# A change to a kernel

A Trainium2 kernel in raw Bass. Each change is traced through the code before it is run; then its result is given, and at the end why.

## The inputs

From the reference program:

~~~python
kernel_name = 'mk_seq_preln_d1_jaxref_r8_be46c2'
~~~

The reference program's inputs, by name, type and shape:

~~~text
L0_attn_x: float32 [16, 256, 128]
L0_attn_ln1_g: float32 [128]
L0_attn_ln1_b: float32 [128]
L0_attn_Wk: float32 [128, 128]
L0_attn_Wv: float32 [128, 128]
L0_attn_Wr: float32 [128, 128]
L0_attn_Wo: float32 [128, 128]
L0_attn_time_decay: float32 [128]
L0_attn_time_first: float32 [128]
L0_attn_mix_k: float32 [128]
L0_attn_mix_v: float32 [128]
L0_attn_mix_r: float32 [128]
L0_attn_ln2_g: float32 [128]
L0_attn_ln2_b: float32 [128]
L0_attn_Wfk: float32 [128, 512]
L0_attn_Wfv: float32 [512, 128]
L0_attn_Wfr: float32 [128, 128]
L0_ffn_w12: float32 [8, 512, 128]
L0_ffn_w3: float32 [8, 128, 256]
L0_ffn_gate_w: float32 [8, 128]
~~~

## The kernel

This version passes the check below. Parts that the changes do not touch are left out, as marked.

~~~python
import concourse.bass as bass
from concourse import mybir
from concourse.alu_op_type import AluOpType as ALU
from contextlib import ExitStack
F32 = mybir.dt.float32
BF16 = mybir.dt.bfloat16
I32 = mybir.dt.int32
U32 = mybir.dt.uint32
ACT = mybir.ActivationFunctionType
B, L, D = 16, 256, 128
P = 128
TOKENS = B * L
TILES = TOKENS // P
TPC = 4
CT = TPC * P
BPC = CT // L
CHUNKS = TILES // TPC
FFN = 4 * D
FB = FFN // P
E, H = 8, 256
LN_EPS = 1e-5
WKV_EPS = 1e-8
VEC = {n: i for i, n in enumerate(
    ["ln1_g", "ln1_b", "mix_k", "mix_v", "mix_r", "ln2_g", "ln2_b", "time_decay", "time_first"])}
WOFF = {}
# ... lines 26 to 29 left out
WCOLS = _at
TOPK = 2
ROW = D + 2
REGION = TOKENS + P
EW = 2 * H + 2 * D
SLOTS = TOKENS * TOPK // P + E
IDLE = E
RESULTS = TOKENS * TOPK
PAIRS = SLOTS // 2
BUFS = 6
NOWHERE = 2 * RESULTS
def build(nc, x_in, w_in, v_in, experts_in, out):
    ctx = ExitStack()
    with ctx:
        def sb(name, shape, dt=F32):
            return ctx.enter_context(nc.sbuf_tensor(name, shape, dt))
        def bank(name):
            return ctx.enter_context(nc.psum_tensor(name, [P, CT], F32))
        def sem(name):
            return ctx.enter_context(nc.semaphore(name))
# ... lines 50 to 78 left out
        sc = sb("sc", [P, TPC, E]); eq = sb("eq", [P, TPC, E])
        low = sb("low", [P, TOPK, TPC]); higher = sb("higher", [P, TOPK, TPC])
        best = sb("best", [P, TOPK, TPC]); hot = sb("hot", [P, TOPK, TPC, E]); both = sb("both", [P, TPC, E], BF16)
        gap = sb("gap", [P, TPC]); egap = sb("egap", [P, TPC])
        esum = sb("esum", [P, TPC]); prob = sb("prob", [P, TPC, TOPK])
        seen = sb("seen", [P, E], BF16); chunk_seen = sb("chunk_seen", [P, E], BF16)
        spot = sb("spot", [P, TPC, E]); spots = sb("spots", [P, TOPK, TPC, E])
        pos_of = [sb(f"pos{n}", [P, TOPK, TPC], U32) for n in range(2)]
        total = sb("total", [P, E]); total_i = sb("total_i", [P, E], I32)
        ntile_i = sb("ntile_i", [P, E], I32); ntile = sb("ntile", [P, E]); cum = sb("cum", [P, E])
        ones_e = sb("ones_e", [P, E]); slot_no = sb("slot_no", [P, SLOTS])
        past = sb("past", [P, SLOTS, E]); past_tiles = sb("past_tiles", [P, SLOTS, E])
        slot_e = sb("slot_e", [P, SLOTS]); slot_first = sb("slot_first", [P, SLOTS])
        slot_row = sb("slot_row", [P, SLOTS], I32); slot_w = sb("slot_w", [P, SLOTS], I32)
        pair_slot = sb("pair_slot", [P, BUFS, PAIRS // BUFS]); used = sb("used", [P, TOPK, BUFS, PAIRS // BUFS])
        rounds_used = sb("rounds_used", [P, TOPK, BUFS]); last_scatter = sb("last_scatter", [P, TOPK, BUFS], I32)
        w_exp = sb("w_exp", [P, E * EW])
        xg = [sb(f"xg{n}", [P, 2, ROW]) for n in range(BUFS)]
        xgT = [sb(f"xgT{n}", [P, 2, P]) for n in range(2)]
        w_up = [sb(f"w_up{n}", [P, 2, 2 * H]) for n in range(2)]
        th = sb("th", [P, 2, H]); gate_h = sb("gate_h", [P, 2, H])
        hid = [sb(f"hid{n}", [P, 2, H // P, P]) for n in range(2)]
        yo = [sb(f"yo{n}", [P, 2, D]) for n in range(BUFS)]
        result_row = [sb(f"result_row{n}", [P, 2], U32) for n in range(BUFS)]
        o_all = sb("o_all", [P, TOPK, TILES, D])
        rows_d = nc.dram_tensor("rows_d", [E * REGION + IDLE * P, ROW], F32, kind="Internal").ap()
        res_d = nc.dram_tensor("res_d", [RESULTS, D], F32, kind="Internal").ap()
        p_up = [ctx.enter_context(nc.psum_tensor(f"p_up{n}", [P, 2, CT], F32)) for n in range(2)]
        p_h = [p_up[0][:, 0, :], p_up[0][:, 1, :]]; p_k = p_up[1][:, 0, :]; p_v = p_up[1][:, 1, :]
        p_tr = bank("p_tr"); p_r = bank("p_r"); p_tok = bank("p_tok"); p_f = bank("p_f")
        names = """x_first x_second x_rest weights_in vecs_in zeroed ident_ready halves ew_ready ew2_ready decay_ready
        ln1_stats ln1_moments ln1_var ln1_rstd z1_ready nm1_ready nm2_ready y1_ready z1_T xn_ready
        r_done k_done v_done exp_done gate_r gate_r1 ekv_ready num_ready den_ready den_eps rden_ready gated_ready rw_ready
        wo_done x2_ready res_ready ln2_stats ln2_moments ln2_var ln2_rstd z2_ready z2_T yn_ready ysum_ready
        rr_done trr_ready fk_done relu_done kk_ready fv_done ffn_ready x3_ready mix_rest_ready w_mixed
        ln3_stats x3_kept ln3_moments ln3_var ln3_rstd xm_ready xm_T xmT_ready scores_done stored
        pads consts scores_in picking both_ready gap_ready egap_ready
        esum_ready prob1 prob2 chunk_seen_ready seen_ready rank_done spot_ready spots_ready pos_ready rows_copied
        labelled order_known
        dispatched idle_filled pad_filled total_done total_int table_steps table_w table_row table_used
        z1_wait_taken y1_wait_taken experts_in
        xg_T xgT_ready up_done tanh_ready gate_h_ready hid_ready down_done
        yo_ready""".split() + [f"o_in{k}_{c}" for k in range(TOPK) for c in range(CHUNKS)]\
            + ["lower_added", "lower_added_pool", "higher_added"]
        names += [f"{n}{b}" for n in ("xg_loaded", "scattered") for b in range(BUFS)]
        S = {n: sem(n) for n in names}
        def W(n):
            a, b = WOFF[n]
            return w_sb[:, a:b]
        def V(n):
            return vec[:, VEC[n]:VEC[n] + 1]
        def is_last(c):
            return isinstance(c, int) and c == CHUNKS - 1
        def after_dispatched(eng, c):
            if not is_last(c):
                after(eng, "dispatched", 16 * TPC * TOPK * c)
        def after(eng, name, count):
            if isinstance(count, int) and count <= 0:
                return
            eng.wait_ge(S[name], count)
        def upto(count):
            return min(count, CHUNKS) if isinstance(count, int) else count
        LN1_GROUPS = [(0, 1), (1, 2), (2, 5), (5, CHUNKS)]
        def after_ln1(eng, c):
            group = [n for n, (first, last) in enumerate(LN1_GROUPS) if not isinstance(c, int) or first <= c < last][-1]
            eng.wait_ge(S["nm1_ready"], group + 1)
        def tiles(c):
            return slice(c * TPC, (c + 1) * TPC)
        def tiles_of(c):
            return bass.ds(c * TPC, TPC)
        block = ctx.enter_context(nc.Block())
        def pipeline(eng, steps):
            lags = [lag for _, lag in steps]
            first, last = min(lags), CHUNKS - 1 + max(lags)
            lo, hi = max(lags) + 1, CHUNKS - 1 + min(lags)
            def turn(i):
                for step, lag in steps:
                    if not isinstance(i, int) or 0 <= i - lag < CHUNKS:
                        step(i - lag)
            for i in range(first, lo):
                turn(i)
            with eng.Fori(lo, hi + 1) as i:
                turn(i)
            for i in range(hi + 1, last + 1):
                turn(i)
        def rounds(eng, steps, first_round):
            lags = [lag for _, lag in steps]
            last_round = (PAIRS - 1 + min(lags) - (BUFS - 1)) // BUFS
            def turn(r, u):
                for step, lag in steps:
                    if not isinstance(r, int) or 0 <= r * BUFS + u - lag < PAIRS:
                        off, place = divmod(u - lag, BUFS)
                        step(r * BUFS + (u - lag), r + off, place)
            for i in range(min(lags), first_round * BUFS):
                turn(i // BUFS, i % BUFS)
            with eng.Fori(first_round, last_round + 1) as r:
                for u in range(BUFS):
                    turn(r, u)
            for i in range((last_round + 1) * BUFS, PAIRS + max(lags)):
                turn(i // BUFS, i % BUFS)
        def fill_pads(eng, experts):
            for e in experts:
                n = eng.value_load(total_i[0:1, e:e + 1], min_val=0, max_val=TOKENS)
                eng.dma_start(rows_d[bass.ds(n + e * REGION, P), :], pad[:, :]).then_inc(S["pad_filled"], 16)
        DVE_CHUNKS = 5
        def add_result(eng, k, c, done):
            eng.wait_ge(S[f"o_in{k}_{c}"], 16)
            eng.tensor_tensor(x_all[:, tiles(c), :], x_all[:, tiles(c), :], o_all[:, k, tiles(c), :],
                              ALU.add).then_inc(S[done], 1)
        @block.sync
        def _(sp):
            sp.dma_start(x_all[:, 0:TPC, :], x_in[:, 0:TPC, :]).then_inc(S["x_first"], 16)
            sp.dma_start(x_all[:, TPC:2 * TPC, :], x_in[:, TPC:2 * TPC, :]).then_inc(S["x_second"], 16)
            sp.dma_start(x_all[:, 2 * TPC:, :], x_in[:, 2 * TPC:, :]).then_inc(S["x_rest"], 16)
            def keep(c):
                after(sp, "x3_ready", c + 1)
                sp.dma_start(x_all[:, tiles_of(c), :], x3[:, :, :]).then_inc(S["x3_kept"], 16)
            pipeline(sp, [(keep, 0)])
            sp.wait_ge(S["total_int"], 1)
            sp.wait_ge(S["pads"], 3)
            fill_pads(sp, range(0, E, 2))
            def first_rows(q):
                return [nc.values_load(slot_row[0:1, bass.ds(q * 2 + n, 1)], engines=(mybir.EngineType.SP,),
                                       min_val=0, max_val=E * REGION + (IDLE - 1) * P) for n in range(2)]
            sp.wait_ge(S["table_row"], 1)
            early = [first_rows(q) for q in range(2)]
            sp.wait_ge(S["pad_filled"], 16 * E)
            sp.wait_ge(S["idle_filled"], 16)
            sp.wait_ge(S["dispatched"], 16 * TILES * TOPK)
            def load(q, r, u):
                first_row = early[q] if isinstance(q, int) and q < len(early) else first_rows(q)
                after(sp, "yo_ready", q - BUFS + 1)
                for n in range(2):
                    sp.dma_start(xg[u][:, n, :], rows_d[bass.ds(first_row[n], P), :]).then_inc(S[f"xg_loaded{u}"], 16)
            rounds(sp, [(load, 0)], 1)
            sp.wait_ge(S["table_used"], 1)
            for k in range(TOPK):
                written = [nc.values_load(last_scatter[0:1, k, u:u + 1], engines=(mybir.EngineType.SP,), min_val=32,
                                          max_val=32 * PAIRS // BUFS) for u in range(BUFS)]
                for u in range(BUFS):
                    sp.wait_ge(S[f"scattered{u}"], written[u])
                res_v = res_d[k * TOKENS:(k + 1) * TOKENS, :].rearrange("(p t) d -> p t d", p=P)
                for c in range(CHUNKS):
                    sp.dma_start(o_all[:, k, tiles(c), :], res_v[:, tiles(c), :]).then_inc(S[f"o_in{k}_{c}"], 16)
        @block.gpsimd
        def _(pool):
            pool.memset(ident[:, :], 0.0).then_inc(S["zeroed"], 1)
            pool.memset(neg_half[:, :, :], -0.5).then_inc(S["halves"], 1)
            pool.memset(xn[:, :, 0:1], 0.0)
            pool.memset(yn[:, :, 0:1], 0.0)
            pool.memset(decay[:, :], 0.0).then_inc(S["zeroed"], 1)
            pool.wait_ge(S["zeroed"], 2)
            pool.affine_select(out=ident[:, :], in_=ident[:, :], compare_op=ALU.not_equal, fill=1.0, base=0,
                               pattern=[[-1, P]], channel_multiplier=1).then_inc(S["ident_ready"], 1)
            pool.memset(ones[:, :], 1.0).then_inc(S["consts"], 1)
            pool.memset(tri[:, :], 1.0).then_inc(S["consts"], 1)
            pool.memset(pad[:, :], 0.0).then_inc(S["pads"], 1)
            pool.wait_ge(S["pads"], 1)
            pool.memset(pad[:, D:D + 1].bitcast(I32), NOWHERE).then_inc(S["pads"], 1)
            pool.memset(ones_e[:, :], 1.0).then_inc(S["consts"], 1)
            pool.wait_ge(S["consts"], 2)
            pool.affine_select(out=tri[:, :], in_=tri[:, :], compare_op=ALU.is_gt, fill=0.0, base=0,
                               pattern=[[1, P]], channel_multiplier=-1).then_inc(S["consts"], 1)
            small = dict(channel_multiplier=0, allow_small_or_imprecise_dtypes=True)
            pool.iota(rev[:, :, :], pattern=[[0, TPC], [-1, E]], base=E, **small).then_inc(S["consts"], 1)
            pool.iota(region[:, :, :], pattern=[[0, TPC], [REGION, E]], base=0, **small).then_inc(S["consts"], 1)
            pool.iota(slot_no[:, :], pattern=[[1, SLOTS]], base=0, **small).then_inc(S["consts"], 1)
            pool.iota(pair_slot[:, :, :], pattern=[[2, BUFS], [2 * BUFS, PAIRS // BUFS]], base=0, **small)\
                .then_inc(S["consts"], 1)
            pool.iota(token_no[:, :], pattern=[[1, TILES]], base=0, channel_multiplier=TILES,
                      allow_small_or_imprecise_dtypes=True).then_inc(S["consts"], 1)
            pool.wait_ge(S["pads"], 2)
            pool.memset(pad[:, D + 1:D + 2], 0.0).then_inc(S["pads"], 1)
            pool.wait_ge(S["halves"], 1)
            def ln1_power(n):
                first, last = LN1_GROUPS[n]
                part = slice(first * TPC, last * TPC)
                pool.wait_ge(S["ln1_var"], last)
                pool.tensor_tensor(rs1[:, :, part], var1[:, :, part], neg_half[:, :, part], ALU.pow).then_inc(S["ln1_rstd"], 1)
                pool.wait_ge(S["ln1_rstd"], n + 1)
                pool.tensor_tensor(nm1[:, :, part], rs1[:, :, part],
                                   neg1[:, part].rearrange("p (o t) -> p o t", o=1).to_broadcast([P, 2, (last - first) * TPC]),
                                   ALU.mult).then_inc(S["nm1_ready"], 1)
            for n in range(len(LN1_GROUPS) - 1):
                ln1_power(n)
            def last_ln1_power(c):
                if isinstance(c, int) and c == 0:
                    ln1_power(len(LN1_GROUPS) - 1)
            def ln2_power(c):
                after(pool, "ln2_var", c + 1)
                after(pool, "z2_ready", c)
                pool.tensor_tensor(rs2[:, :], var2[:, :], neg_half[:, 0, 0:TPC], ALU.pow).then_inc(S["ln2_rstd"], 1)
                after(pool, "ln2_rstd", c + 1)
                pool.tensor_tensor(nm2[:, :], rs2[:, :], neg2[:, :], ALU.mult).then_inc(S["nm2_ready"], 1)
            def add_residual(c):
                after(pool, "x2_ready", c + 1)
                pool.tensor_tensor(x_all[:, tiles_of(c), :], x_all[:, tiles_of(c), :], x2[:, :, :], ALU.add)\
                    .then_inc(S["res_ready"], 1)
            def gate_sums(c):
                after(pool, "gate_r1", c + 1)
                after(pool, "num_ready", c + 1)
                after(pool, "rw_ready", c)
                pool.tensor_tensor(gated[:, :], tr[:, :], num[:, :], ALU.mult).then_inc(S["gated_ready"], 1)
            def add_ffn(c):
                after(pool, "ffn_ready", c + 1)
                after(pool, "res_ready", c + 1)
                after(pool, "x3_kept", 16 * c)
                after(pool, "xm_ready", c)
                pool.tensor_tensor(x3[:, :, :], ffn[:, :].rearrange("p (t d) -> p t d", t=TPC),
                                   x_all[:, tiles_of(c), :], ALU.add).then_inc(S["x3_ready"], 1)
            def shift_sum(c):
                after(pool, "yn_ready", c + 1)
                after(pool, "fk_done", FB * c)
                pool.tensor_tensor(ysum[:, :, :], yn[:, :, 1:L + 1], yn[:, :, 0:L], ALU.add)\
                    .then_inc(S["ysum_ready"], 1)
            def ln3_power(c):
                after(pool, "ln3_var", c + 1)
                after(pool, "xm_ready", c)
                pool.tensor_tensor(rs3[:, :], var3[:, :], neg_half[:, 0, 0:TPC], ALU.pow).then_inc(S["ln3_rstd"], 1)
            def dispatch(c, tiles):
                if 0 in tiles:
                    after(pool, "rows_copied", c + 1)
                    after(pool, "labelled", c + 1)
                    after(pool, "prob2", c + 1)
                    after(pool, "pos_ready", c + 1)
                for t in tiles:
                    for k in range(TOPK):
                        row = pos_of[is_last(c)][:, k, t:t + 1]
                        pool.indirect_dma_start(
                            out=rows_d[:, :], out_offset=bass.IndirectOffsetOnAxis(ap=row, axis=0),
                            in_=rows_of[is_last(c)][:, t, k, :], in_offset=None, bounds_check=c + E * REGION, oob_is_err=False)\
                            .then_inc(S["dispatched"], 16)
            def dispatch_first(c):
                dispatch(c, [0, 1])
            def dispatch_second(c):
                dispatch(c, [2, 3])
            pipeline(pool, [(add_ffn, 3), (shift_sum, 2), (add_residual, 2), (ln3_power, 3), (last_ln1_power, 2),
                            (dispatch_first, 4), (ln2_power, 1), (dispatch_second, 4), (gate_sums, 0)])
            def scatter(q, r, u):
                after(pool, "yo_ready", q + 1)
                for n in range(2):
                    row = result_row[u][:, n:n + 1]
                    pool.indirect_dma_start(
                        out=res_d[:, :], out_offset=bass.IndirectOffsetOnAxis(ap=row, axis=0),
                        in_=yo[u][:, n, :], in_offset=None, bounds_check=q + RESULTS, oob_is_err=False)\
                        .then_inc(S[f"scattered{u}"], 16)
            rounds(pool, [(scatter, 0)], 0)
            pool.wait_ge(S["x3_kept"], 16 * CHUNKS)
            for c in range(DVE_CHUNKS, CHUNKS):
                add_result(pool, 0, c, "lower_added_pool")
            for u in range(BUFS):
                pool.wait_ge(S[f"scattered{u}"], 32 * PAIRS // BUFS)
        @block.scalar
        def _(act):
            act.dma_start(vec[:, :], v_in).then_inc(S["vecs_in"], 16)
            act.dma_start(w_sb[:, :], w_in).then_inc(S["weights_in"], 16)
            act.dma_start(w_exp[:, :], experts_in).then_inc(S["experts_in"], 16)
            act.wait_ge(S["pads"], 3)
            act.dma_start(rows_d[E * REGION:, :].rearrange("(k p) w -> p k w", p=P),
                          pad[:, :].rearrange("p (o w) -> p o w", o=1).to_broadcast([P, IDLE, ROW])).then_inc(S["idle_filled"], 16)
            act.wait_ge(S["vecs_in"], 16)
            act.activation(ew[:, 0:1], V("time_decay"), ACT.Exp).then_inc(S["ew_ready"], 1)
            act.wait_ge(S["ew_ready"], 1)
            act.activation(ew[:, 1:2], ew[:, 0:1], ACT.Exp, scale=-1.0).then_inc(S["ew2_ready"], 1)
            act.wait_ge(S["zeroed"], 2)
            act.wait_ge(S["ew2_ready"], 1)
            dv = decay[:, :].rearrange("p (b l) -> p b l", b=BPC)
            act.activation(dv[:, :, 1:L], dv[:, :, 1:L], ACT.Identity, bias=ew[:, 1:2]).then_inc(S["decay_ready"], 1)
            mix = vec[:, VEC["mix_k"]:VEC["mix_k"] + 3]
            act.activation(rest_mix[:, :], mix, ACT.Copy, scale=-1.0, bias=1.0).then_inc(S["mix_rest_ready"], 1)
            act.wait_ge(S["mix_rest_ready"], 1)
            act.wait_ge(S["weights_in"], 16)
            for n, w in enumerate(["Wk", "Wv", "Wr"]):
                act.activation(w_mix[:, n, 0, :], W(w), ACT.Copy, scale=mix[:, n:n + 1])
                act.activation(w_mix[:, n, 1, :], W(w), ACT.Copy, scale=rest_mix[:, n:n + 1]).then_inc(S["w_mixed"], 1)
            act.activation(wfv_half[:, :], W("Wfv"), ACT.Copy, scale=0.5).then_inc(S["w_mixed"], 1)
            def normed_x(c):
                after(act, "z1_T", c + 1)
                after(act, "r_done", c)
                act.activation(xn[:, :, 1:L + 1], p_tr[:, :].rearrange("p (b l) -> p b l", b=BPC), ACT.Identity,
                               bias=V("ln1_b"), scale=V("ln1_g")).then_inc(S["xn_ready"], 1)
            def first_apply(c):
                after_ln1(act, c)
                after(act, "z1_T", c)
                after(act, "z1_wait_taken", c)
                act.activation(z1_wait[:, :], V("mix_k"), ACT.Copy).then_inc(S["z1_wait_taken"], 1)
                for t in range(TPC):
                    xt = x_all[:, bass.ds(c * TPC + t, 1), :].rearrange("p o d -> p (o d)")
                    last = act.activation(z1[:, t, :], xt, ACT.Identity, scale=rs1[:, 1, bass.ds(c * TPC + t, 1)],
                                          bias=nm1[:, 1, bass.ds(c * TPC + t, 1)])
                last.then_inc(S["z1_ready"], 1)
            def first_norm(c):
                after_ln1(act, c)
                after(act, "x2_ready", c)
                after(act, "y1_wait_taken", c)
                act.activation(y1_wait[:, :], V("mix_k"), ACT.Copy).then_inc(S["y1_wait_taken"], 1)
                for t in range(TPC):
                    xt = x_all[:, bass.ds(c * TPC + t, 1), :].rearrange("p o d -> p (o d)")
                    last = act.activation(y1[:, t, :], xt, ACT.Identity, scale=rs1[:, 0, bass.ds(c * TPC + t, 1)],
                                          bias=nm1[:, 0, bass.ds(c * TPC + t, 1)])
                last.then_inc(S["y1_ready"], 1)
            def second_apply(c):
                after(act, "nm2_ready", c + 1)
                after(act, "z2_T", c)
                for t in range(TPC):
                    last = act.activation(z2[:, t, :], x2[:, t, :], ACT.Identity, scale=rs2[:, t:t + 1],
                                          bias=nm2[:, t:t + 1])
                last.then_inc(S["z2_ready"], 1)
            def exps(c):
                after(act, "k_done", c + 1)
                after(act, "den_ready", c)
                pk = p_k[:, :].rearrange("p (b l) -> p b l", b=BPC)
                act.activation(ek[:, :, 0:1], pk[:, :, 0:1], ACT.Exp, bias=V("time_first"))
                act.activation(ek[:, :, 1:L], pk[:, :, 1:L], ACT.Exp).then_inc(S["exp_done"], 1)
            def tanh_r(c):
                after(act, "r_done", c + 1)
                after(act, "gated_ready", c)
                act.activation(tr[:, :], p_r[:, :], ACT.Tanh, scale=0.5).then_inc(S["gate_r"], 1)
                after(act, "gate_r", c + 1)
                act.activation(tr[:, :], tr[:, :], ACT.Copy, bias=1.0).then_inc(S["gate_r1"], 1)
            def normed_y(c):
                after(act, "z2_T", c + 1)
                after(act, "ysum_ready", c)
                after(act, "rr_done", c)
                act.activation(yn[:, :, 1:L + 1], p_tr[:, :].rearrange("p (b l) -> p b l", b=BPC), ACT.Identity,
                               bias=V("ln2_b"), scale=V("ln2_g")).then_inc(S["yn_ready"], 1)
            def gate_y(c):
                after(act, "rr_done", c + 1)
                after(act, "ffn_ready", c)
                act.activation(trr[:, :], p_tok[:, :], ACT.Tanh, scale=0.5).then_inc(S["trr_ready"], 1)
            def relu(f):
                def step(c):
                    after(act, "fv_done", FB * (c - 1) + f + 1)
                    after(act, "fk_done", FB * c + f + 1)
                    act.activation(hr[:, f, :], p_h[f % 2][:, :], ACT.Relu, scale=0.5).then_inc(S["relu_done"], 1)
                return step
            def square(f):
                def step(c):
                    after(act, "relu_done", FB * c + f + 1)
                    act.activation(kk[:, f, :], hr[:, f, :], ACT.Square).then_inc(S["kk_ready"], 1)
                return step
            def normed_m(c):
                after(act, "xm_T", c + 1)
                after(act, "scores_done", c)
                act.activation(xmT[:, :], p_tr[:, :], ACT.Copy).then_inc(S["xmT_ready"], 1)
            def copy_rows(c):
                after(act, "xm_ready", c + 1)
                after_dispatched(act, c)
                twice = xm[:, :, :].rearrange("p t (o d) -> p t o d", o=1).to_broadcast([P, TPC, TOPK, D])
                act.activation(rows_of[is_last(c)][:, :, :, 0:D], twice, ACT.Copy).then_inc(S["rows_copied"], 1)
            def gap_exp(c):
                after(act, "gap_ready", c + 1)
                after(act, "prob2", c)
                act.activation(egap[:, :], gap[:, :], ACT.Exp).then_inc(S["egap_ready"], 1)
# ... lines 433 to 441 left out
            def tanh(q, _, u):
                after(act, "up_done", q + 1)
                after(act, "gate_h_ready", q)
                act.activation(th[:, :, :], p_up[u % 2][:, :, 0:H], ACT.Tanh, scale=0.5).then_inc(S["tanh_ready"], 1)
            def turned_rows(q, _, u):
                after(act, "xg_T", q + 1)
                after(act, "up_done", q - 1)
                act.activation(xgT[u % 2][:, :, :], p_tr[:, 0:2 * P].rearrange("p (n m) -> p n m", n=2), ACT.Copy)\
                    .then_inc(S["xgT_ready"], 1)
            def expert_weights(q, _, u):
                act.load(loaded, slot_w[0:1, bass.ds(q * 2, 2)])
                for n in range(2):
                    first_col = act.snap(loaded[n], min_val=0, max_val=(E - 1) * EW)
                    act.activation(w_up[u % 2][:, n, :], w_exp[:, bass.ds(first_col, 2 * H)], ACT.Copy)
            rounds(act, [(turned_rows, -1), (tanh, 0), (expert_weights, -2)], 1)
            for c in range(CHUNKS):
                act.wait_ge(S["higher_added"], c + 1)
                act.dma_start(out[:, tiles(c), :], x_all[:, tiles(c), :]).then_inc(S["stored"], 16)
            act.wait_ge(S["stored"], 16 * CHUNKS)
        @block.tensor
        def _(pe):
# ... lines 463 to 465 left out
            def warm_up(products, unread):
                for _ in range(products):
                    pe.matmul(unread[:, :], ident[:, :], W("Wfk"), start=True, stop=True)
            warm_up(1, p_f)
            pe.wait_ge(S["w_mixed"], 4)
            def turn_tiles(src, done):
                for t in range(TPC):
                    mm = pe.transpose(p_tr[:, t * P:(t + 1) * P], src[:, t, :], ident[:, :])
                mm.then_inc(S[done], 1)
            def turn_x(c):
                after(pe, "z1_ready", c + 1)
                after(pe, "xmT_ready", c - 3)
                if isinstance(c, int):
                    after(pe, "yn_ready", c - 2)
                    after(pe, "xn_ready", c)
                turn_tiles(z1, "z1_T")
            def project(n, p_out, done, guards):
                def step(c):
                    after(pe, "xn_ready", c + 1)
                    for name, count in guards(c):
                        after(pe, name, count)
                    o = p_out[:, :].rearrange("p (b l) -> p b l", b=BPC)
                    pe.matmul(o, w_mix[:, n, 0, :], xn[:, :, 1:L + 1], start=True, stop=False)
                    pe.matmul(o, w_mix[:, n, 1, :], xn[:, :, 0:L], start=False, stop=True).then_inc(S[done], 1)
                return step
            k_in = project(0, p_k, "k_done", lambda c: [("exp_done", c)])
            v_in = project(1, p_v, "v_done", lambda c: [("ekv_ready", c)])
            r_in = project(2, p_r, "r_done", lambda c: [("gate_r", c), ("spot_ready", c - 3)])
            def attn_out(c):
                after(pe, "rw_ready", c + 1)
                after(pe, "trr_ready", c)
                for t in range(TPC):
                    mm = pe.matmul(p_tok[:, t * P:(t + 1) * P], rw[:, t * P:(t + 1) * P], W("Wo"),
                                   start=True, stop=True)
                mm.then_inc(S["wo_done"], 1)
            def turn_y(c):
                after(pe, "z2_ready", c + 1)
                after(pe, "xn_ready", upto(c + 3))
                if isinstance(c, int):
                    after(pe, "xmT_ready", c - 1)
                turn_tiles(z2, "z2_T")
            def gate_in(c):
                after(pe, "yn_ready", c + 1)
                after(pe, "x2_ready", c + 1)
                for t in range(TPC):
                    tile = yn[:, t // 2, 1 + (t % 2) * P:1 + (t % 2 + 1) * P]
                    mm = pe.matmul(p_tok[:, t * P:(t + 1) * P], tile, W("Wfr"), start=True, stop=True)
                mm.then_inc(S["rr_done"], 1)
            def ffn_in(f):
                def step(c):
                    after(pe, "ysum_ready", c + 1)
                    after(pe, "relu_done", FB * c + f - 1)
                    pe.matmul(p_h[f % 2][:, :], W("Wfk")[:, f * P:(f + 1) * P],
                              ysum[:, :, :].rearrange("p b l -> p (b l)"), start=True, stop=True)\
                        .then_inc(S["fk_done"], 1)
                return step
            def ffn_out(f):
                def step(c):
                    after(pe, "kk_ready", FB * c + f + 1)
                    if f == 0:
                        after(pe, "ffn_ready", c)
                    for t in range(TPC):
                        mm = pe.matmul(p_f[:, t * P:(t + 1) * P], kk[:, f, t * P:(t + 1) * P],
                                       wfv_half[:, f * P:(f + 1) * P],
                                       start=(f == 0 and t == 0), stop=(f == FB - 1 and t == TPC - 1))
                    mm.then_inc(S["fv_done"], 1)
                return step
            def turn_m(c):
                if is_last(c):
                    after(pe, "trr_ready", CHUNKS)
                    warm_up(3, p_tok)
                after(pe, "xm_ready", c + 1)
                after(pe, "yn_ready", upto(c + 2))
                if isinstance(c, int):
                    after(pe, "xmT_ready", c)
                turn_tiles(xm, "xm_T")
            def scores(c):
                after(pe, "xmT_ready", c + 1)
                after(pe, "gate_r", upto(c + 4))
                if isinstance(c, int):
                    after(pe, "spot_ready", c)
                for t in range(TPC):
                    mm = pe.matmul(p_r[:, t * E:(t + 1) * E], xmT[:, t * P:(t + 1) * P], W("gate"), start=True, stop=True)
                mm.then_inc(S["scores_done"], 1)
            def ranks(c):
                after(pe, "both_ready", c + 1)
                after(pe, "scores_in", c + 1)
                r = p_r[:, 0:TPC * E].rearrange("p (t e) -> p t e", t=TPC)
                after(pe, "seen_ready", c + 1)
                pe.matmul(r, tri[:, :], both[:, :, :], start=True, stop=False)
                for t in range(TPC - 1):
                    pe.matmul(r[:, t + 1:, :], ones[:, :], both[:, t:t + 1, :].to_broadcast([P, TPC - 1 - t, E]),
                              start=False, stop=False)
                pe.matmul(r, ones[:, :], seen[:, :].rearrange("p (o e) -> p o e", o=1).to_broadcast([P, TPC, E]),
                          start=False, stop=True).then_inc(S["rank_done"], 1)
            pipeline(pe, [(gate_in, 3), (r_in, 1), (ffn_in(0), 3), (attn_out, 2), (ffn_in(1), 3), (ffn_in(2), 3),
                          (turn_m, 4), (ffn_out(0), 3), (turn_x, 0), (scores, 4), (ffn_in(3), 3), (ffn_out(1), 3),
                          (ffn_out(2), 3), (ffn_out(3), 3), (k_in, 0), (turn_y, 2), (ranks, 4), (v_in, 0)])
            pe.wait_ge(S["seen_ready"], CHUNKS + 1)
            pe.wait_ge(S["spot_ready"], CHUNKS)
            pe.matmul(p_r[:, 0:E], ones[:, :], seen[:, :], start=True, stop=True).then_inc(S["total_done"], 1)
            pe.wait_ge(S["table_w"], 1)
# ... lines 568 to 571 left out
            def turn_rows(q, r, u):
                after(pe, f"xg_loaded{u}", r * 32 + 32)
                after(pe, "xgT_ready", q)
                for n in range(2):
                    mm = pe.transpose(p_tr[:, n * P:(n + 1) * P], xg[u][:, n, 0:D], ident[:, :])
                mm.then_inc(S["xg_T"], 1)
            def up(q, _, u):
                after(pe, "xgT_ready", q + 1)
                for n in range(2):
                    for h in range(2 * H // P):
                        mm = pe.matmul(p_up[u % 2][:, n, h * P:(h + 1) * P], w_up[u % 2][:, n, h * P:(h + 1) * P],
                                       xgT[u % 2][:, n, :], start=True, stop=True)
                mm.then_inc(S["up_done"], 1)
            def down(q, _, u):
                pe.load(loaded, slot_w[0:1, bass.ds(q * 2, 2)])
                first_col = [pe.snap(value, min_val=0, max_val=(E - 1) * EW) for value in loaded]
                after(pe, "hid_ready", q + 1)
                after(pe, "yo_ready", q - 1)
                for n in range(2):
                    for j in range(2):
                        mm = pe.matmul((p_r, p_f)[u % 2][:, n * D:(n + 1) * D], hid[u % 2][:, n, j, :],
                                       w_exp[:, bass.ds(first_col[n] + (2 * H + j * D), D)],
                                       start=(j == 0), stop=(j == 1))
                mm.then_inc(S["down_done"], 1)
            rounds(pe, [(turn_rows, -1), (up, 0), (down, 1)], 1)
        @block.vector
        def _(dve):
            dve.memset(seen[:, :], 0.0).then_inc(S["seen_ready"], 1)
            def moments(src, st, mv, which, c):
                for t in range(TPC):
                    last = dve.bn_stats(st[:, t, :], src(t))
                last.then_inc(S[which + "_stats"], 1)
                after(dve, which + "_stats", c + 1)
                w = int(which[2]) - 1
                dve.tensor_copy(moments_wait[:, w:w + 1], st[:, TPC - 1, 0:1])
                for t in range(TPC):
                    last = dve.bn_aggr(mv[:, t, :], st[:, t, :])
                last.then_inc(S[which + "_moments"], 1)
                after(dve, which + "_moments", c + 1)
            def ln1(c):
                if isinstance(c, int) and c < 2:
                    dve.wait_ge(S["x_first" if c == 0 else "x_second"], 16)
                else:
                    dve.wait_ge(S["x_rest"], 16)
                moments(lambda t: x_all[:, bass.ds(c * TPC + t, 1), :].rearrange("p o d -> p (o d)"), st1, mv1, "ln1", c)
                dve.tensor_scalar(neg1[:, tiles_of(c)], mv1[:, :, 0], -1.0, None, ALU.mult)
                dve.tensor_scalar(var1[:, 0, tiles_of(c)], mv1[:, :, 1], LN_EPS, None, ALU.add)
                dve.tensor_scalar(var1[:, 1, tiles_of(c)], mv1[:, :, 1], 1.0 + LN_EPS, LN_EPS * LN_EPS, ALU.mult, ALU.add)\
                    .then_inc(S["ln1_var"], 1)
            def ln1_group(n):
                first, last = LN1_GROUPS[n]
                if last - first == 1:
                    ln1(first)
                else:
                    with dve.Fori(first, last) as c:
                        ln1(c)
            for n in range(len(LN1_GROUPS) - 1):
                ln1_group(n)
            def last_ln1(c):
                if isinstance(c, int) and c == 0:
                    ln1_group(len(LN1_GROUPS) - 1)
            dve.wait_ge(S["decay_ready"], 1)
            dve.wait_ge(S["consts"], 9)
            def wkv_sums(c):
                after(dve, "exp_done", c + 1)
                after(dve, "v_done", c + 1)
                ekf = ek[:, :, :].rearrange("p b l -> p (b l)")
                dve.tensor_tensor(ekv[:, :], ekf, p_v[:, :], ALU.mult).then_inc(S["ekv_ready"], 1)
                dve.tensor_tensor_scan(den[:, :], decay[:, :], ekf, 0.0, ALU.mult, ALU.add).then_inc(S["den_ready"], 1)
                after(dve, "den_ready", c + 1)
                dve.tensor_scalar(den[:, :], den[:, :], WKV_EPS, None, ALU.add).then_inc(S["den_eps"], 1)
                after(dve, "ekv_ready", c + 1)
                dve.tensor_tensor_scan(num[:, :], decay[:, :], ekv[:, :], 0.0, ALU.mult, ALU.add)\
                    .then_inc(S["num_ready"], 1)
            def invert(c):
                after(dve, "den_eps", c + 1)
                dve.reciprocal(rden[:, :], den[:, :]).then_inc(S["rden_ready"], 1)
            def receptance(c):
                after(dve, "gated_ready", c + 1)
                after(dve, "rden_ready", c + 1)
                after(dve, "wo_done", c)
                dve.tensor_tensor(rw[:, :], gated[:, :], rden[:, :], ALU.mult).then_inc(S["rw_ready"], 1)
            def ln2(c):
                after(dve, "wo_done", c + 1)
                after(dve, "y1_ready", c + 1)
                after(dve, "res_ready", c)
                dve.scalar_tensor_tensor(out=x2[:, :, :], in0=p_tok[:, :].rearrange("p (t d) -> p t d", t=TPC),
                                         scalar=0.5, in1=y1[:, :, :], op0=ALU.mult, op1=ALU.add)\
                    .then_inc(S["x2_ready"], 1)
                after(dve, "x2_ready", c + 1)
                moments(lambda t: x2[:, t, :], st2, mv2, "ln2", c)
                after(dve, "nm2_ready", c)
                dve.tensor_scalar(neg2[:, :], mv2[:, :, 0], -1.0, None, ALU.mult)
                dve.tensor_scalar(var2[:, :], mv2[:, :, 1], LN_EPS, None, ALU.add).then_inc(S["ln2_var"], 1)
            def gated_ffn(c):
                after(dve, "fv_done", FB * (c + 1))
                after(dve, "trr_ready", c + 1)
                after(dve, "x3_ready", c)
                dve.scalar_tensor_tensor(out=ffn[:, :], in0=trr[:, :], scalar=1.0, in1=p_f[:, :],
                                         op0=ALU.add, op1=ALU.mult).then_inc(S["ffn_ready"], 1)
            def ln3(c):
                after(dve, "x3_ready", c + 1)
                moments(lambda t: x3[:, t, :], st3, mv3, "ln3", c)
                after(dve, "ln3_rstd", c)
                dve.tensor_scalar(var3[:, :], mv3[:, :, 1], LN_EPS, None, ALU.add).then_inc(S["ln3_var"], 1)
            def ln3_apply(c):
                after(dve, "ln3_rstd", c + 1)
                after(dve, "xm_T", c)
                after(dve, "rows_copied", c)
                for t in range(TPC):
                    last = dve.tensor_scalar(xm[:, t, :], x3[:, t, :], mv3[:, t, 0:1], rs3[:, t:t + 1],
                                             ALU.subtract, ALU.mult)
                last.then_inc(S["xm_ready"], 1)
            def flat(ap, o):
                return ap.rearrange("p (t o) -> p t o", o=1).to_broadcast([P, TPC, E])
            PICKS = 10
            def picked(c, ins, n):
                ins.then_inc(S["picking"], 1)
                after(dve, "picking", c * PICKS + n)
            def pick_one(c, k, n, sc):
                picked(c, dve.tensor_reduce(best[:, k, :], sc, mybir.AxisListType.X, ALU.max), n + 1)
                picked(c, dve.tensor_tensor(eq[:, :, :], sc, flat(best[:, k, :], E), ALU.is_equal), n + 2)
                picked(c, dve.tensor_tensor(eq[:, :, :], eq[:, :, :], rev[:, :, :], ALU.mult), n + 3)
                picked(c, dve.tensor_reduce(low[:, k, :], eq[:, :, :], mybir.AxisListType.X, ALU.max), n + 4)
                picked(c, dve.tensor_tensor(hot[:, k, :, :], rev[:, :, :], flat(low[:, k, :], E), ALU.is_equal), n + 5)
            def pick(c):
                after(dve, "scores_done", c + 1)
                scores = p_r[:, 0:TPC * E].rearrange("p (t e) -> p t e", t=TPC)
                pick_one(c, 0, 0, scores)
                dve.scalar_tensor_tensor(out=sc[:, :, :], in0=hot[:, 0, :, :], scalar=-3.0e38, in1=scores,
                                         op0=ALU.mult, op1=ALU.add).then_inc(S["scores_in"], 1)
                after(dve, "scores_in", c + 1)
                pick_one(c, 1, 5, sc[:, :, :])
                after(dve, "rank_done", c)
                dve.tensor_tensor(both[:, :, :], hot[:, 0, :, :], hot[:, 1, :, :], ALU.add).then_inc(S["both_ready"], 1)
                dve.tensor_tensor(gap[:, :], best[:, 1, :], best[:, 0, :], ALU.subtract).then_inc(S["gap_ready"], 1)
            def place(c):
                after(dve, "rank_done", c + 1)
                dve.tensor_tensor(spot[:, :, :], region[:, :, :], p_r[:, 0:TPC * E].rearrange("p (t e) -> p t e", t=TPC),
                                  ALU.add).then_inc(S["spot_ready"], 1)
                with nc.allow_low_precision(reason="whole numbers up to TPC"):
                    dve.tensor_reduce(chunk_seen[:, :], both[:, :, :].rearrange("p t e -> p e t"), mybir.AxisListType.X,
                                      ALU.add).then_inc(S["chunk_seen_ready"], 1)
                after(dve, "spot_ready", c + 1)
                for k in range(TOPK):
                    last = dve.tensor_tensor(spots[:, k, :, :], hot[:, k, :, :], spot[:, :, :], ALU.mult)
                last.then_inc(S["spots_ready"], 1)
                after(dve, "chunk_seen_ready", c + 1)
                dve.tensor_tensor(seen[:, :], seen[:, :], chunk_seen[:, :], ALU.add).then_inc(S["seen_ready"], 1)
                after(dve, "spots_ready", c + 1)
                after_dispatched(dve, c)
                with nc.allow_low_precision(reason="whole numbers under 2**24, summed in float32"):
                    dve.tensor_reduce(pos_of[is_last(c)][:, :, :], spots[:, :, :, :], mybir.AxisListType.X, ALU.add)\
                        .then_inc(S["pos_ready"], 1)
            def label(c):
                after(dve, "egap_ready", c + 1)
                dve.tensor_scalar(esum[:, :], egap[:, :], 1.0, None, ALU.add).then_inc(S["esum_ready"], 1)
                dve.tensor_tensor(higher[:, 0, :], low[:, 0, :], low[:, 1, :], ALU.is_lt)
                dve.tensor_tensor(higher[:, 1, :], low[:, 1, :], low[:, 0, :], ALU.is_lt).then_inc(S["order_known"], 1)
                after(dve, "order_known", c + 1)
                after_dispatched(dve, c)
                rows = rows_of[is_last(c)]
                for k in range(TOPK):
                    last = dve.scalar_tensor_tensor(out=rows[:, :, k, D].bitcast(I32), in0=higher[:, k, :],
                                                    scalar=float(TOKENS), in1=token_no[:, tiles_of(c)],
                                                    op0=ALU.mult, op1=ALU.add)
                last.then_inc(S["labelled"], 1)
                after(dve, "esum_ready", c + 1)
                dve.reciprocal(prob[:, :, 0], esum[:, :]).then_inc(S["prob1"], 1)
                after(dve, "prob1", c + 1)
                dve.tensor_copy(rows[:, :, 0, D + 1], prob[:, :, 0])
                dve.tensor_tensor(rows[:, :, 1, D + 1], prob[:, :, 0], egap[:, :], ALU.mult).then_inc(S["prob2"], 1)
            pipeline(dve, [(place, 4), (ln3, 3), (last_ln1, 2), (label, 4), (wkv_sums, 0), (ln3_apply, 3), (ln2, 1),
                           (invert, 0), (pick, 3), (gated_ffn, 2), (receptance, 0)])
            steps_made = [0]
            def link(ins):
                steps_made[0] += 1
                ins.then_inc(S["table_steps"], 1)
                dve.wait_ge(S["table_steps"], steps_made[0])
            dve.wait_ge(S["total_done"], 1)
            link(dve.tensor_copy(total[:, :], p_r[:, 0:E]))
            dve.tensor_copy(total_i[:, :], total[:, :]).then_inc(S["total_int"], 1)
            link(dve.tensor_scalar(ntile_i[:, :], total[:, :], float(P - 1), None, ALU.add))
            link(dve.tensor_scalar(ntile_i[:, :], ntile_i[:, :], P.bit_length() - 1, None, ALU.arith_shift_right))
            link(dve.tensor_copy(ntile[:, :], ntile_i[:, :]))
            link(dve.tensor_tensor_scan(cum[:, :], ones_e[:, :], ntile[:, :], 0.0, ALU.mult, ALU.add))
            over_e = lambda ap: ap.rearrange("p (s o) -> p s o", o=1).to_broadcast([P, SLOTS, E])
            over_s = lambda ap: ap.rearrange("p (o e) -> p o e", o=1).to_broadcast([P, SLOTS, E])
            link(dve.tensor_tensor(past[:, :, :], over_e(slot_no[:, :]), over_s(cum[:, :]), ALU.is_ge))
            link(dve.tensor_reduce(slot_e[:, :], past[:, :, :], mybir.AxisListType.X, ALU.add))
            dve.tensor_scalar(slot_w[:, :], slot_e[:, :], float(E - 1), float(EW), ALU.min, ALU.mult)\
                .then_inc(S["table_w"], 1)
            link(dve.tensor_tensor(past_tiles[:, :, :], past[:, :, :], over_s(ntile[:, :]), ALU.mult))
            link(dve.tensor_reduce(slot_first[:, :], past_tiles[:, :, :], mybir.AxisListType.X, ALU.add))
            link(dve.tensor_tensor(slot_first[:, :], slot_no[:, :], slot_first[:, :], ALU.subtract))
            link(dve.tensor_scalar(slot_first[:, :], slot_first[:, :], float(P), None, ALU.mult))
            dve.scalar_tensor_tensor(out=slot_row[:, :], in0=slot_e[:, :], scalar=float(REGION), in1=slot_first[:, :],
                                     op0=ALU.mult, op1=ALU.add).then_inc(S["table_row"], 1)
            for k in range(TOPK):
                tiles_until = cum[:, E - TOPK + k:E - TOPK + k + 1]
                last = dve.tensor_scalar(used[:, k, :, :], pair_slot[:, :, :], tiles_until, None, ALU.is_lt)
            link(last)
            link(dve.tensor_reduce(rounds_used[:, :, :], used[:, :, :, :], mybir.AxisListType.X, ALU.add))
            dve.tensor_scalar(last_scatter[:, :, :], rounds_used[:, :, :], 1.0, 32.0, ALU.max, ALU.mult)\
                .then_inc(S["table_used"], 1)
            def gate_hidden(q, _, u):
                after(dve, "tanh_ready", q + 1)
                after(dve, "hid_ready", q)
                dve.scalar_tensor_tensor(out=gate_h[:, :, :], in0=th[:, :, :], scalar=1.0, in1=p_up[u % 2][:, :, 0:H],
                                         op0=ALU.add, op1=ALU.mult).then_inc(S["gate_h_ready"], 1)
                after(dve, "gate_h_ready", q + 1)
                after(dve, "down_done", q - 1)
                dve.tensor_tensor(hid[u % 2][:, :, :, :].rearrange("p n j m -> p n (j m)"), gate_h[:, :, :],
                                  p_up[u % 2][:, :, H:2 * H], ALU.mult).then_inc(S["hid_ready"], 1)
            def weigh(q, r, u):
                after(dve, "down_done", q + 1)
                after(dve, f"scattered{u}", r * 32)
                dve.tensor_copy(result_row[u][:, :].rearrange("p (n o) -> p n o", o=1),
                                xg[u][:, :, D:D + 1].bitcast(U32))
                for n in range(2):
                    last = dve.tensor_scalar(yo[u][:, n, :], (p_r, p_f)[u % 2][:, n * D:(n + 1) * D],
                                             xg[u][:, n, D + 1:D + 2], 0.5, ALU.mult, ALU.mult)
                last.then_inc(S["yo_ready"], 1)
            rounds(dve, [(gate_hidden, 0), (weigh, 1)], 2)
            dve.wait_ge(S["x3_kept"], 16 * CHUNKS)
            for c in range(DVE_CHUNKS):
                add_result(dve, 0, c, "lower_added")
            for c in range(CHUNKS):
                if c < DVE_CHUNKS:
                    dve.wait_ge(S["lower_added"], c + 1)
                else:
                    dve.wait_ge(S["lower_added_pool"], c - DVE_CHUNKS + 1)
                add_result(dve, 1, c, "higher_added")
def kernel(**inputs):
    import numpy as np
    import concourse.bacc as bacc
    from concourse.bass_utils import run_bass_kernel_spmd as run
    a = {k.replace("L0_attn_", "").replace("L0_ffn_", ""): np.asarray(v) for k, v in inputs.items()}
    arrays = {
        "x": a["x"].reshape(TILES, P, D).transpose(1, 0, 2),
        "weights": np.concatenate([a["Wk"], a["Wv"], a["Wr"], a["Wo"], a["Wfr"], a["Wfk"],
                                   a["Wfv"].reshape(FB, P, D).transpose(1, 0, 2).reshape(P, FFN),
                                   a["gate_w"].T], axis=1),
        "vecs": np.stack([a[n] for n in VEC], axis=1),
        "experts": np.concatenate([a["w12"].transpose(2, 0, 1),
                                   a["w3"].transpose(2, 0, 1).reshape(2, P, E, D).transpose(1, 2, 0, 3).reshape(P, E, 2 * D)],
                                  axis=2).reshape(P, E * EW),
    }
    arrays = {k: np.ascontiguousarray(v) for k, v in arrays.items()}
    nc = bacc.Bacc("TRN2", target_bir_lowering=False, num_devices=1)
    args = [nc.dram_tensor(k, v.shape, F32, kind="ExternalInput").ap() for k, v in arrays.items()]
    args.append(nc.dram_tensor("out", [P, TILES, D], F32, kind="ExternalOutput").ap())
    build(nc, *args)
    r = run(nc, [arrays], core_ids=[0])
    return r.results[0]["out"].transpose(1, 0, 2).reshape(B, L, D)
~~~

## The check

Each version is built for the chip and then run in the instruction-level simulator with its race detector on. The run must end, and the outputs must be finite and agree with the reference within bounds. A version can fail by a data race, a semaphore race, a deadlock, NaN or inf, wrong values, a read of memory that it has not written, or a refusal by the build. The simulator fills memory that was never written with NaN and refuses most reads of bytes that still belong to an earlier tile. The race detector takes semaphore waits and drains, with what follows from them, as order. Queue order serves between TensorE's matmuls and transposes, except in the row-tile case below; on another engine it does not order a compute instruction's write after an earlier compute instruction's read, whatever the distance. It also counts as data races, when nothing orders them, two engines on one PSUM bank and 32-partition quadrant, reads included; two matmuls from different row tiles of one tiling mode into one bank and quadrant; and two Pool instructions in which different Q7 cores both read or both write the same 16 partitions, the cores being counted from each operand's start partition. A wait on an engine's compute instruction covers its earlier compute instructions. Most reads of SBUF or PSUM bytes last written under another tensor's name are refused, padding included.

## Change 1, to the kernel above

~~~diff
--- before.py
+++ after.py
@@ -181,6 +181,9 @@
                 n = eng.value_load(total_i[0:1, e:e + 1], min_val=0, max_val=TOKENS)
                 eng.dma_start(rows_d[bass.ds(n + e * REGION, P), :], pad[:, :]).then_inc(S["pad_filled"], 16)
         DVE_CHUNKS = 5
+        def is_last_pair(q):
+            assert (RESULTS - (E - 1)) // P + E - 1 <= SLOTS - 2
+            return isinstance(q, int) and q == PAIRS - 1
         def add_result(eng, k, c, done):
             eng.wait_ge(S[f"o_in{k}_{c}"], 16)
             eng.tensor_tensor(x_all[:, tiles(c), :], x_all[:, tiles(c), :], o_all[:, k, tiles(c), :],
@@ -314,7 +317,13 @@
                 dispatch(c, [2, 3])
             pipeline(pool, [(add_ffn, 3), (shift_sum, 2), (add_residual, 2), (ln3_power, 3), (last_ln1_power, 2),
                             (dispatch_first, 4), (ln2_power, 1), (dispatch_second, 4), (gate_sums, 0)])
+            def add_lower():
+                pool.wait_ge(S["x3_kept"], 16 * CHUNKS)
+                for c in range(DVE_CHUNKS, CHUNKS):
+                    add_result(pool, 0, c, "lower_added_pool")
             def scatter(q, r, u):
+                if is_last_pair(q):
+                    add_lower()
                 after(pool, "yo_ready", q + 1)
                 for n in range(2):
                     row = result_row[u][:, n:n + 1]
@@ -323,9 +332,6 @@
                         in_=yo[u][:, n, :], in_offset=None, bounds_check=q + RESULTS, oob_is_err=False)\
                         .then_inc(S[f"scattered{u}"], 16)
             rounds(pool, [(scatter, 0)], 0)
-            pool.wait_ge(S["x3_kept"], 16 * CHUNKS)
-            for c in range(DVE_CHUNKS, CHUNKS):
-                add_result(pool, 0, c, "lower_added_pool")
             for u in range(BUFS):
                 pool.wait_ge(S[f"scattered{u}"], 32 * PAIRS // BUFS)
         @block.scalar
@@ -783,7 +789,13 @@
                 after(dve, "down_done", q - 1)
                 dve.tensor_tensor(hid[u % 2][:, :, :, :].rearrange("p n j m -> p n (j m)"), gate_h[:, :, :],
                                   p_up[u % 2][:, :, H:2 * H], ALU.mult).then_inc(S["hid_ready"], 1)
+            def add_lower():
+                dve.wait_ge(S["x3_kept"], 16 * CHUNKS)
+                for c in range(DVE_CHUNKS):
+                    add_result(dve, 0, c, "lower_added")
             def weigh(q, r, u):
+                if is_last_pair(q):
+                    add_lower()
                 after(dve, "down_done", q + 1)
                 after(dve, f"scattered{u}", r * 32)
                 dve.tensor_copy(result_row[u][:, :].rearrange("p (n o) -> p n o", o=1),
@@ -793,9 +805,6 @@
                                              xg[u][:, n, D + 1:D + 2], 0.5, ALU.mult, ALU.mult)
                 last.then_inc(S["yo_ready"], 1)
             rounds(dve, [(gate_hidden, 0), (weigh, 1)], 2)
-            dve.wait_ge(S["x3_kept"], 16 * CHUNKS)
-            for c in range(DVE_CHUNKS):
-                add_result(dve, 0, c, "lower_added")
             for c in range(CHUNKS):
                 if c < DVE_CHUNKS:
                     dve.wait_ge(S["lower_added"], c + 1)
~~~

### Trace

1. The diff, hunk by hunk.
   - Hunk 1 adds `is_last_pair(q)`, with an assertion over RESULTS, E, P and SLOTS. It is true only for a Python int equal to `PAIRS - 1`.
   - Hunk 2 (Pool) adds `add_lower()`, which waits on `x3_kept` and calls `add_result(pool, 0, c, "lower_added_pool")` for c = 5..7. `scatter` calls it when `is_last_pair(q)`.
   - Hunk 3 (Pool) removes the same wait and adds from after `rounds(pool, [(scatter, 0)], 0)`.
   - Hunk 4 (DVE) adds the same kind of function for c = 0..4 with `lower_added`, called from `weigh` when `is_last_pair(q)`.
   - Hunk 5 (DVE) removes the wait and adds after `rounds(dve, ...)`.
   - Touched: x_all, o_all, `x3_kept`, `o_in0_c`, `lower_added`, `lower_added_pool`.

2. Constants. TOKENS = 4096, TILES = 32, CHUNKS = 8, RESULTS = 8192. SLOTS = 64 + 8 = 72, PAIRS = 36, BUFS = 6. The last pair is q = 35, with u = 5 and slots 70 and 71.

3. Does the assertion stop the build? (8192 - 7) // 128 = 63, plus 7 is 70, and SLOTS - 2 = 70. 70 <= 70 holds, so it does not.

4. Is the bound also the true one for early reading of the lower results? The label adds TOKENS where `low` is smaller. `low` is E minus the expert number, so the higher expert goes to rows 4096 and up. The lower one is at most expert 6. The tiles of experts 0..6 number at most (8192 + 7*127) // 128 = 9081 // 128 = 70. For k = 0, `tiles_until` is `cum[:, 6:7]`, and pair 35 has `pair_slot` 70. 70 < 70 is false, so `last_scatter[0, 5]` is at most 5 * 32 = 160. SP's k = 0 waits never need scatter 35.

5. DVE, trips run by hand. `rounds(dve, [(gate_hidden, 0), (weigh, 1)], 2)` has lags 0 and 1, and last_round = (35 + 0 - 5) // 6 = 5.
   - The head is i = 0..11 with ints: i = 0 does gate_hidden(0), and i = 1 does gate_hidden(1) and weigh(0).
   - The Fori covers r = 2..5. At r = 3, u = 0 it does gate_hidden(18) and weigh(17). At r = 5, u = 5 it does gate_hidden(35) and weigh(34).
   - The tail is range(36, 37). For i = 36, r = 6 and u = 0, gate_hidden(36) is skipped and weigh gets q = 35, with divmod(-1, 6) = (-1, 5), so r = 5 and place 5. This q is an int equal to PAIRS - 1.
   The DVE call is therefore emitted once, just before weigh(35).

6. Does DVE's earlier placement form a cycle? It waits for `x3_kept` 128, raised by SP's `keep` DMAs long before. It waits for `o_in0_0..4`, which SP issues after all loads, `table_used` and the k = 0 `scattered` counts. The loads end with q = 35, which needs `yo_ready` 30; weigh(0..34) gives 35. `scattered0..4` need at most 192, from scatter(30..34), which need `yo_ready` up to 35. Buffer 5 needs at most 160, from scatter(29). None needs weigh(35). SP issues every k = 0 load before its k = 1 waits, so this wait can be met.

7. Pool, trips run by hand. `rounds(pool, [(scatter, 0)], 0)` has lags [0] and last_round = (35 + 0 - 5) // 6 = 5.
   - Head: `range(min(lags), first_round * BUFS)` = range(0, 0), with no trips.
   - Fori(0, 6): r is a loop value. First trip q = 0..5, middle trip r = 3 gives q = 18..23, last trip r = 5 gives q = 30..35. The body is traced once with u = 0..5 and q = `r * BUFS + (u - lag)`, which is not an int.
   - Tail: `range((last_round + 1) * BUFS, PAIRS + max(lags))` = range(36, 36), with no trips.

8. Does any Pool call of `scatter` have an int q of 35? Step 7 shows none has an int q at all. `rounds` tests `not isinstance(r, int)` for exactly this loop value, and `return isinstance(q, int) and q == PAIRS - 1` gives False for each of the six traced bodies. Pool's `add_lower()` is defined and never called.

9. Is there another source of `lower_added_pool`? The removed Pool block held the wait on `x3_kept` and the three calls to `add_result(pool, 0, c, "lower_added_pool")`. The only other place with them is the uncalled function. The Pool block is printed whole, and the omitted lines in the scalar and tensor blocks lie outside it. The semaphore stays at 0.

10. Who waits on it? After its rounds, DVE loops over c. For c = 0..4, `lower_added` reaches 5, so those waits pass. At c = 5, `dve.wait_ge(S["lower_added_pool"], c - DVE_CHUNKS + 1)` asks for 1 against a value of 0, and never passes. `higher_added` stops at 5, so ACT stops at `act.wait_ge(S["higher_added"], c + 1)` for c = 5, which asks for 6. Pool itself still reaches 192 on each `scattered{u}` and ends.

11. Could a race be met earlier? DVE's adds in x_all chunks 0..4 follow `x3_kept` 128 and the full 16 of each `o_in0_c`. That full 16 is what the Trainium skill's DMA page gives as data landed. The add for k = 1 waits on `lower_added`. In res_d, the k = 0 loads read rows 0..4095. Slots 70 and 71 hold no lower result by step 4, so scatter(35) writes none of those rows. weigh(35) touches yo5, result_row5, xg5 and p_f, none of which the adds use. No new unordered pair appears.

12. Operands. The DVE adds keep the SBUF tensors and shapes of the removed ones, and no new allocation is made. Nothing printed gives the builder a reason to refuse.

13. Weighing. The DVE move is sound and the pair bound is exact. The Pool move depends on an int q that its lag-0 rounds never supply, so its three adds vanish from the program. The forecast is that DVE waits for ever on `lower_added_pool` >= 1 at c = 5, on every schedule, with ACT behind it. No earlier fault was found, so a deadlock is expected first.

Verdict before the run: it deadlocks (chance of passing: 3 in 100).

### Result

The version deadlocked.

~~~text
DeadlockException: Deadlock detected!
simulate(): machine quiescent with 5 timeline(s) still parked — deadlock:
  The program has branches, so an instruction said to be still to come may never run.
  Core 0: DVE is stuck at I-5000 (EventSemaphore, just before kernel.py:189): lower_added_pool (Sem221) is 0 and must be >= 1. Nothing found on this core adds to it.
  Core 0: PL is stuck at I-5022 (EventSemaphore): barrier_Pool_Activation_PE_DVE_SP_gather (Sem96) is 2 and must be >= 4. ACT I-5013 (Drain, just after kernel.py:465) would add 1, but comes 4 instructions after I-2339, where ACT is stuck; 1 more instruction would add to it.
  Core 0: PE is stuck at I-5016 (EventSemaphore, just after kernel.py:598): barrier_Pool_Activation_PE_DVE_SP_release (Sem97) is 0 and must be >= 1. PL I-5023 (EventSemaphore) would add 4, but comes 1 instruction after I-5022, where PL is stuck.
  Core 0: SP is stuck at I-5020 (EventSemaphore, just after kernel.py:225): barrier_Pool_Activation_PE_DVE_SP_release (Sem97) is 0 and must be >= 1. PL I-5023 (EventSemaphore) would add 4, but comes 1 instruction after I-5022, where PL is stuck.
  Core 0: ACT is stuck at I-2339 (DMACopy, kernel.py:465): higher_added (Sem222) is 5 and must be >= 6. DVE I-5001 (TensorTensor, kernel.py:189) would add 1, but comes 1 instruction after I-5000, where DVE is stuck; 2 more instructions would add to it.
~~~

## Trying a fix

Steps 8 to 10 found this fault: `lower_added_pool` is 0 at DVE's wait, and nothing adds to it, because Pool's q is never an int. A repair must hand `scatter` q = 35 as an int; lag 1 moves that pair to the tail and keeps the early adds.

~~~diff
--- before.py
+++ after.py
@@ -332,5 +332,5 @@
                         in_=yo[u][:, n, :], in_offset=None, bounds_check=q + RESULTS, oob_is_err=False)\
                         .then_inc(S[f"scattered{u}"], 16)
-            rounds(pool, [(scatter, 0)], 0)
+            rounds(pool, [(scatter, 1)], 1)
             for u in range(BUFS):
                 pool.wait_ge(S[f"scattered{u}"], 32 * PAIRS // BUFS)
~~~

The head now gives q = 0..4, Fori(1, 6) gives 5..34, and the tail i = 36 gives q = 35 with place 5, so Pool's three adds run once before scatter(35). SP's lower loads need only scatters up to 34, so no cycle forms. Each buffer still reaches 192. The new risk is an int `bounds_check` in `scatter`; `dispatch` already passes one for its int chunks, so it weighs little. Chance of passing: 93 in 100.

The patched version passed the check.

The run confirms that Pool's lag of 1 brings the three adds back and that the int `bounds_check` is accepted; the patched version was not run on a chip. The patch cures the fault and keeps the early adds on both engines, with no wait beyond those in `add_lower`. It gives up a more compact Pool program: pairs 0..4 and 35 are now unrolled outside the Fori. No other printed place needs mending. The try's "must" is too strong: calling Pool's `add_lower()` after `rounds` would also raise the semaphore, but would give up Pool's early adds.

## Why change 1 failed

The deciding rule is in the code: a Fori body is traced once, and where its loop value is not an int, as here, an `isinstance(q, int)` guard on a q made from that value is False and the body emits none of the guarded instructions; on Pool that body covers all 36 pairs. Before the change, Pool's adds stood after `rounds`, outside any guard, so they were emitted whatever the lag. A chip would hang too: no instruction in the program raises the semaphore.

The trace in hindsight. The forecast was right. Steps 7 and 8 decided it, by finding Pool's tail range(36, 36) empty and no int q in any traced body; step 10's values for `lower_added_pool` and `higher_added` are those of the message. Step 5's finding that DVE's call is emitted is confirmed, since `higher_added` reached 5. Step 9 rested on the scalar and tensor lines left out holding no increment, and the message settles that. The patched version's pass bears out steps 4 and 6 as far as this check goes: the lower adds can stand before the last pair without a cycle or a race.

To carry over. When work is moved behind an `isinstance(q, int)` guard inside a step that a loop helper traces, compute for each engine's own lags and first round whether that trip is unrolled; an engine whose Fori covers the guarded trip with a q that is not an int never emits the work, and waits on what that work alone would raise stay unmet.
